# A change to a kernel

A Trainium2 kernel in raw Bass. Each change is traced through the code before it is run; then its result is given, and at the end why.

## The inputs

From the reference program:

~~~python
kernel_name = 'mk_adaln_d1_jaxref_r2_e56152'
_drawn_inputs = setup_inputs
def setup_inputs(seed: int=0):
    np.random.seed(seed)
    _w = jnp.asarray
    def _L0_attn_setup():
        import jax, jax.numpy as jnp
        import numpy as np
        EPS = 1e-12
        key = jax.random.key(seed)
        k1, k2 = jax.random.split(key)
        b, n, d = (4, 2048, 512)
        x = jax.random.normal(k1, (b, n, d), dtype=jnp.float32)
        W_qkva = jax.random.normal(k2, (3 * d, d), dtype=jnp.float32) * 0.02
        gamma = jnp.ones((d,), dtype=jnp.float32)
        return {'x': x, 'W_qkva': W_qkva, 'gamma': gamma}
    _L0_attn_in = _L0_attn_setup()
    def _L0_ffn_setup():
        import jax, jax.numpy as jnp
        import numpy as np
        BLOCK = 16
        _GRID = jnp.array([0.0, 0.5, 1.0, 1.5, 2.0, 3.0, 4.0, 6.0], dtype=jnp.float32)
        _MID = jnp.array([0.25, 0.75, 1.25, 1.75, 2.5, 3.5, 5.0], dtype=jnp.float32)
        def fp4_quant_dequant(x):
            shape = x.shape
            xb = x.reshape(shape[:-1] + (shape[-1] // BLOCK, BLOCK))
            scale = jnp.max(jnp.abs(xb), axis=-1, keepdims=True) / 6.0
            scale = jnp.maximum(scale, jnp.float32(1e-12))
            xn = xb / scale
            idx = jnp.searchsorted(_MID, jnp.abs(xn))
            q = _GRID[idx] * jnp.sign(xn) * scale
            return q.reshape(shape)
        def fp4_linear(x, w):
            xq = fp4_quant_dequant(x)
            wq = fp4_quant_dequant(w)
            return jnp.einsum('bsk,nk->bsn', xq, wq)
        key = jax.random.key(seed)
        k1, k2, k3, k4 = jax.random.split(key, 4)
        H, I = (512, 1408)
        x = jax.random.normal(k1, (4, 2048, H), dtype=jnp.float32)
        w_gate = jax.random.normal(k2, (I, H), dtype=jnp.float32) * 0.02
        w_up = jax.random.normal(k3, (I, H), dtype=jnp.float32) * 0.02
        w_down = jax.random.normal(k4, (H, I), dtype=jnp.float32) * 0.02
        return {'x': x, 'w_gate': w_gate, 'w_up': w_up, 'w_down': w_down}
    _L0_ffn_in = _L0_ffn_setup()
    _L0_c = _w((lambda *s: np.random.randn(*s).astype(np.float32) * 0.05)(2, 512))
    _L0_wmod = _w((lambda *s: np.random.randn(*s).astype(np.float32) * 0.05)(512, 6 * 512) * 512 ** (-0.5))
    _d = {'L0_attn_x': _L0_attn_in['x'], 'L0_attn_W_qkva': _L0_attn_in['W_qkva'], 'L0_attn_gamma': _L0_attn_in['gamma'], 'L0_ffn_w_gate': _L0_ffn_in['w_gate'], 'L0_ffn_w_up': _L0_ffn_in['w_up'], 'L0_ffn_w_down': _L0_ffn_in['w_down'], 'L0_c': _L0_c, 'L0_wmod': _L0_wmod}
    _x0 = _d['L0_attn_x']
    _d['L0_attn_x'] = jax.random.normal(jax.random.fold_in(jax.random.key(seed), 1), (2, 4096, 512), dtype=_x0.dtype)
    del _x0
    return _d
def setup_inputs(seed=0):
    import zlib
    import numpy as np
    out = dict(_drawn_inputs(seed))
    spreads = {'L0_attn_gamma': (1.0, 0.6)}
    factors = {'L0_ffn_w_gate': 2.689}
    for name, (base, spread) in spreads.items():
        noise = np.random.default_rng([zlib.crc32(name.encode()), seed]).standard_normal(out[name].shape)
        drawn = base * np.exp(spread * noise) if base else spread * noise
        out[name] = jnp.asarray(drawn.astype(out[name].dtype))
    for name, factor in factors.items():
        out[name] = (out[name] * factor).astype(out[name].dtype)
    return out
~~~

## The kernel

This version passes the check below. Parts that the changes do not touch are left out, as marked.

~~~python
from contextlib import ExitStack
import concourse.bass as bass
from concourse import mybir
ALU = mybir.AluOpType
ACT = mybir.ActivationFunctionType
AX = mybir.AxisListType
F32 = mybir.dt.float32
F16 = mybir.dt.float16
BF16 = mybir.dt.bfloat16
I32 = mybir.dt.int32
U16 = mybir.dt.uint16
P = 128
# ... lines 13 to 23 left out
def adaln_block_kernel(nc, x, w_qkva, gamma, w_gate, w_up, w_down, c, w_mod, out):
    B, S, D = x.shape
    F = w_gate.shape[0]
    KD = D // P
# ... lines 28 to 30 left out
    NG = S // GT
    NT = S // P
    CH = D // P
# ... lines 34 to 45 left out
    with ExitStack() as ctx:
        def sb(name, shape, dt=F32):
            return ctx.enter_context(nc.sbuf_tensor(name, shape, dt))
        def sem(name):
            return ctx.enter_context(nc.semaphore(name))
# ... lines 51 to 55 left out
        one_ca, sa, one_cb, sbb, gb = (sb(n, [P, B, D]) for n in ("one_ca", "sa", "one_cb", "sbb", "gb"))
        ident = sb("ident", [P, P])
        minus_half, minus_one, ln_eps, h_minus, spare = (
# ... lines 59 to 62 left out
        silu_c = sb("silu_c", [P, KD, B])
# ... lines 64 to 66 left out
        def col(name, n=1):
            if name not in cols:
                cols[name] = (sum(k for _, k in cols.values()), n)
            at, n = cols[name]
            assert at + n <= 56
            return small[:, at:at + n]
        arena = sb("arena", [P, ARENA])
        used = [0]
        def view(n):
            used[0] += n
            assert used[0] <= ARENA, used[0]
            return arena[:, used[0] - n:used[0]]
        bank = [ctx.enter_context(nc.psum_tensor(f"bank{n}", [P, 512], F32)) for n in range(8)]
        def wait(eng, s, value):
            if not (isinstance(value, int) and value <= 0):
                eng.wait_ge(s, value)
# ... lines 83 to 97 left out
        wmod = view(KD * 6 * D).rearrange("p (n k m) -> p n k m", n=6, k=KD)
        SLOT = (1, 0, 2, 4, 3, 5)
        used[0] = 0
        uT = [None, None]
        mix_bits = view(CH * GT).bitcast(U16).rearrange("p (h j m t) -> p h j m t", h=2, j=NJ, m=CH)
        decay = [view(GT) for _ in range(2)]
        w_s = view(NBF)
        w_r = view(NBF)
        uT[1] = view(KD * GT).bitcast(F16).rearrange("p (j h k t) -> p h j k t", h=2, j=NJ, k=KD)
        w_raw, w_pair = view(F), view(F)
        w_half = w_pair.bitcast(F16).rearrange("p (h n) -> p h n", h=2)
        w_step = w_pair.bitcast(BF16)[:, 0:F]
        mixT_bits = view(NJ * D).bitcast(U16).rearrange("p (h j c) -> p h j c", h=2, j=NJ)
        xr = view(NJ * D).rearrange("p (j d) -> p j d", j=NJ)
        assert used[0] <= KD * 6 * D
        used[0] = KD * 6 * D
# ... lines 114 to 122 stand in the diff
        u = view(NJ * D).rearrange("p (j d) -> p j d", j=NJ)
        raw_gate, raw_up = (t[:, :].bitcast(F32) for t in wgu_flat)
        raw_down = [t[:, :].bitcast(F32) for t in wd_flat]
        wq_nat = [t[:, 0:CH * D].rearrange("p (n k) -> p n k", n=CH) for t in (*raw_down, raw_up)]
# ... lines 127 to 134 left out
        silu_wide_ready, mix_row_ready, mix_row_copied = sem("silu_wide_ready"), sem("mix_row_ready"), sem("mix_row_copied")
        gamma_copied, ga_copied = sem("gamma_copied"), sem("ga_copied")
        ca0_ready, h0_ready, u0_loaded = sem("ca0_ready"), sem("h0_ready"), sem("u0_loaded")
        max_turned, max_diagonal, max_copied = sem("max_turned"), sem("max_diagonal"), sem("max_copied")
# ... lines 139 to 143 left out
        ffn_rows_kept, ffn_rows_loaded = sem("ffn_rows_kept"), sem("ffn_rows_loaded")
        mod_ready, mod_copied, row_ready = sem("mod_ready"), sem("mod_copied"), sem("row_ready")
        vec_turned = sem("vec_turned")
        ga_row_ready, ga_row_copied = sem("ga_row_ready"), sem("ga_row_copied")
        ga_turned, setup_step = sem("ga_turned"), sem("setup_step")
        max_ready, max_all = sem("max_ready"), sem("max_all")
# ... lines 150 to 171 left out
        NGA = B * NG
        q_bank, t_bank = bank[0:2], bank[6:8]
        kv_banks, a_banks = (bank[2], bank[3], bank[7]), (bank[4], bank[5], bank[6])
        TWO_BANKS = 2 * CH
        def turn_of(n):
            return n % 2 if n < TWO_BANKS else (n - TWO_BANKS) % 3
        def kv_bank(i, m):
            return kv_banks[turn_of(CH * i + m)]
        def a_bank(i, m):
            return a_banks[turn_of(CH * i + m)]
        def bank_free(n):
            return n - 1 if n < TWO_BANKS + 2 else 0 if n == TWO_BANKS + 2 else n - 2
# ... lines 184 to 195 stand in the diff
        def wmod_part(part):
            return wmod[:, SLOT.index(part)]
        def mod_row(part):
            return wmod_part(part)[0:B, 0, :]
        def keep_row(eng, n, kept):
            eng.dma_start(mod_dram[n], mod_row(ROWS[n][0])).then_inc(kept, 16)
        def spread_row(eng, n, loaded):
            eng.dma_start(ROWS[n][1][:, :, :], mod_dram[n].unsqueeze(0).broadcast_to([P, B, D])).then_inc(loaded, 16)
        ga_row = mod_row(2)
# ... lines 205 to 210 left out
        NW = KF + CH
        assert NW == NGA - 1
# ... lines 213 to 229 left out
        used[0] = KD * 6 * D
# ... lines 231 to 241 left out
        used[0] = ARENA - 3 * NJ * D
        gated = [view(D) for _ in range(2)]
        used[0] = ARENA - 2 * NJ * D
        h = [view(F) for _ in range(2)]
        x_res = [view(D) for _ in range(2)]
        used[0] = 0
# ... lines 248 to 250 left out
        BN, MEAN, VAR, RSTD, MR, SMAX, TWO_P, PH, DSC, HK = (slice(0, 6), slice(6, 7), slice(7, 8), slice(8, 9),
# ... lines 252 to 263 left out
        f_bn_ready, f_mv_ready, f_var_ready = sem("f_bn_ready"), sem("f_mv_ready"), sem("f_var_ready")
# ... lines 265 to 278 left out
        with nc.Block() as block:
            @block.sync
            def _(sp):
# ... lines 282 to 287 left out
                def load_modulation(part):
                    sp.dma_start(wmod_part(part), w_mod_part[part]).then_inc(wmod_loaded[part], 16)
                def load_maximum(raw, src, w):
                    sp.dma_start(raw.rearrange("p (n k) -> p n k", k=src.shape[1]),
                                 src.rearrange("(n p) k -> p n k", p=P)).then_inc(raw_loaded[w], 16)
                def load_halves(part):
                    for ks, loaded in ((slice(0, KD // 2), first_half_loaded[part]), (slice(KD // 2, KD), wmod_loaded[part])):
                        sp.dma_start(wmod_part(part)[:, ks], w_mod_part[part][:, ks]).then_inc(loaded, 16)
                sp.dma_start(xs[0], x_group[0]).then_inc(xs_loaded[0], 16)
# ... lines 297 to 314 stand in the diff
                sp.wait_ge(max_ready, 4)
                load_maximum(raw_up, w_up, 1)
                for half, raw in enumerate(raw_down):
                    load_maximum(raw, w_down[half * D // 2:(half + 1) * D // 2], 2)
                def turn_u(i, p):
                    wait(sp, q_ready, CH * (i - 1))
# ... lines 321 to 329 left out
                def turn_mix(i):
                    sp.wait_ge(mix_split, CH * (i + 1))
# ... lines 332 to 339 left out
                def load_weights(w):
                    if w < KF:
                        sp.dma_start(w_raw[:, 0:D], w_gate_tile[w]).then_inc(w_loaded, 16)
                        sp.dma_start(w_raw[:, D:2 * D], w_up_tile[w]).then_inc(w_loaded, 16)
                    elif w < NW:
# ... lines 345 to 353 stand in the diff
                def weight_turns(i, first, last):
                    for w in weights_near(i):
                        at = weight_at(w, LOW)
                        if at[0] == i and first <= at[1] <= last:
# ... lines 358 to 360 left out
                            for src, dst in w_turns(w):
                                sp.dma_start(dst, src, transpose=True).then_inc(wT_loaded, 16)
                def load_group(i):
                    if i < NGA:
# ... lines 365 to 373 left out
                def group(i, p, b, first, last):
# ... lines 375 to 384 left out
                    if i < NGA - 1:
                        turn_u(i + 1, 1 - p)
                        if i == NGA - 2:
                            sp.wait_ge(ssq_ready, NJ * NGA)
# ... lines 389 to 401 left out
                def turn_h(i, p):
                    wait(sp, down_ready, i - 1)
                    sp.nop(nofuse=True)
                    for half, done, loaded in ((0, h_hi_ready, hT_hi_loaded[p]), (1, h_lo_ready, hT_lo_loaded[p])):
                        sp.wait_ge(done, i + 1)
                        sp.nop(nofuse=True)
                        sp.dma_start(hT[p][:, half], h_half[p][:, half], transpose=True).then_inc(loaded, 16)
                def turn_last():
                    wait(sp, down_ready, LAST - 1)
                    sp.nop(nofuse=True)
                    for n, (c0, c1) in enumerate(H_PARTS):
                        for half, done in ((0, h_hi_ready), (1, h_lo_ready)):
                            sp.wait_ge(done, LAST + 1 + n)
                            sp.nop(nofuse=True)
                            sp.dma_start(hT[1][:, half, c0 // P:c1 // P, :], h_half[1][:, half, c0:c1],
                                         transpose=True).then_inc(last_loaded[n][half], 16)
# ... lines 418 to 446 left out
                sp.wait_ge(x1_ready, NJ * NGA)
                sp.dma_start(x1_group[NGA - 1], xr).then_inc(x1_stored, 16)
                for t in range(1, 3):
                    slot(t, t % 2)
                sp.wait_ge(x1_stored, 16 * NGA)
# ... lines 452 to 466 left out
            def _(pool):
                pool.memset(ident[:, :], 0.0).then_inc(ident_zero, 1)
# ... lines 469 to 474 left out
                def shifts(i, p):
                    pool.wait_ge(mv_ready, NJ * (i + 1))
                    pool.tensor_tensor(rstd[:, p, :], mv[:, p, :, 1], ln_eps[:, 0:NJ], ALU.add).then_inc(var_ready, 1)
# ... lines 478 to 483 left out
                def adaln(i, p, b):
                    for j in range(NJ if i else 0):
                        pool.wait_ge(xhat_ready, NJ * i + j + 1)
                        pool.tensor_tensor(u[:, j, :], u[:, j, :], one_ca[:, b, :], ALU.mult).then_inc(ca_ready, 1)
                        pool.wait_ge(ca_ready, NJ * (i - 1) + j + 1)
                        pool.tensor_tensor(u[:, j, :], u[:, j, :], sa[:, b, :], ALU.add).then_inc(h_ready, 1)
# ... lines 490 to 516 left out
                def add_x(i, js):
                    for j in js:
                        if j == 0:
                            pool.wait_ge(xr_loaded, 16 * (i + 1))
                        pool.wait_ge(mix_joined, NJ * i + j + 1)
                        pool.tensor_tensor(xr[:, j, :], mix_rows[j % 2], xr[:, j, :], ALU.add).then_inc(x1_ready, 1)
# ... lines 523 to 537 left out
                def ffn_shifts(i, p):
                    st = fst[:, p, :]
                    pool.wait_ge(f_mv_ready, i + 1)
                    pool.tensor_tensor(st[:, RSTD], st[:, VAR], ln_eps[:, 0:1], ALU.add).then_inc(f_var_ready, 1)
# ... lines 542 to 547 left out
                def ffn_adaln(i, p, b):
# ... lines 549 to 551 left out
                    pool.tensor_tensor(xn[p], xn[p], sbb[:, b, :], ALU.add).then_inc(f_adaln_ready, 1)
                def xq(i, p, b):
# ... lines 554 to 558 left out
                    pool.tensor_tensor(xn[p].rearrange("p (b k) -> p b k", k=BLOCK),
                                       xn[p].rearrange("p (b k) -> p b k", k=BLOCK),
                                       sn_x[p].unsqueeze(2).broadcast_to([P, NBX, BLOCK]), ALU.mult).then_inc(xq_ready, 1)
                def h_scales(i, p):
# ... lines 563 to 566 left out
                    pool.tensor_tensor(sn_h[p], s_h[p], fst[:, p, HK].broadcast_to([P, NBF]),
# ... lines 568 to 571 left out
                def ffn_add_x(i, p):
                    pool.wait_ge(gated_ready, i + 1)
                    wait(pool, x_res_loaded[p], 8 * (i - p) + 16)
                    pool.tensor_tensor(gated[p], gated[p], x_res[p], ALU.add).then_inc(x2_ready, 1)
                pool.wait_ge(ffn_rows_loaded, 16 * NROW)
# ... lines 577 to 582 left out
                add_x(NGA - 2, (0, 1))
                xq(1, 1, 0)
                add_x(NGA - 2, (2, 3))
                for i in range(2, 4):
# ... lines 587 to 596 stand in the diff
                        add_x(NGA - 1, (2, 3))
                        return
                    if b4 is not None:
# ... lines 600 to 609 left out
                ffn_add_x(LAST - 1, 0)
            @block.scalar
            def _(act):
# ... lines 613 to 628 stand in the diff
                    wait(act, u_lo_ready, NJ * i)
                    for j in js:
                        act.activation(u[:, j, :], xs[p][:, j, :], ACT.Identity, scale=rstd[:, p, j:j + 1],
                                       bias=shift[:, p, j:j + 1]).then_inc(xhat_ready, 1)
# ... lines 633 to 640 left out
                def u_hi(i, p):
                    act.wait_ge(rnorm_ready, i + 1)
                    wait_uT(act, i - 1)
                    for j in range(NJ):
                        act.activation(u_half[:, 0, j, :], u[:, j, :], ACT.Copy,
                                       scale=rnorm[:, p, j:j + 1]).then_inc(u_hi_ready, 1)
                def decays(i, m):
                    act.wait_ge(a_ready, CH * i + m + 1)
                    wait(act, mix_split, CH * i + m - 1)
                    act.activation(decay[m % 2], a_bank(i, m)[:, :], ACT.Sigmoid,
                                   scale=col("a_scale")).then_inc(decay_ready, 1)
                def split_mix(i, m):
                    act.wait_ge(mix_ready, CH * i + m + 1)
                    wait(act, mixT_loaded, 16 * i)
                    act.activation(mix_bits[:, :, :, m, :],
                                   decay[m % 2].bitcast(U16).rearrange("p (j t h) -> p h j t", j=NJ, h=2),
                                   ACT.Copy).then_inc(mix_split, 1)
                def join_mix(i, js):
                    act.wait_ge(mixT_loaded, 16 * (i + 1))
                    for j in js:
                        wait(act, x1_ready, NJ * i + j - 1)
                        act.activation(mix_rows[j % 2].bitcast(U16).rearrange("p (c h) -> p c h", h=2),
                                       mixT_bits[:, :, j, :].rearrange("p h c -> p c h"),
                                       ACT.Copy).then_inc(mix_joined, 1)
# ... lines 665 to 668 left out
                    act.activation(w_step[:, 0:n], w_raw[:, 0:n], ACT.Abs, scale=TO_STEP).then_inc(w_step_ready, 1)
                def w_hi(w):
                    act.wait_ge(w_dq_ready, w + 1)
# ... lines 672 to 683 stand in the diff
                    act.activation(wq_hi[:, k, part * D:(part + 1) * D], WQ_BANKS[n][:, :], ACT.Copy,
                                   scale=gamma_scale(part)[:, k:k + 1]).then_inc(wq_hi_ready, 1)
# ... lines 686 to 693 stand in the diff
                    wq_high(n)
                    if n == KD + 1:
                        decays(0, 1)
                def ffn_apply(i, p):
# ... lines 698 to 700 left out
                    act.activation(xn[p], xn_in[p], ACT.Identity, scale=fst[:, p, RSTD],
                                   bias=fst[:, p, MR]).then_inc(f_xhat_ready, 1)
# ... lines 703 to 706 left out
                def x_hi(i, p):
                    act.wait_ge(xq_ready, i + 1)
                    wait(act, xT_loaded[p], 8 * (i - p))
                    act.activation(x_half[p][:, 0, :], xn[p], ACT.Copy).then_inc(x_hi_ready, 1)
                def silu(i, p, b, n):
                    at, w = CHUNKS[n]
                    act.wait_ge(gate_ready, NC * i + n + 1)
                    if n == 0:
                        wait(act, h_lo_ready, i - 1)
                    act.activation(h[p][:, at:at + w], g_bank[n][:, 0:w], ACT.Silu,
                                   scale=col("gate_scale", B)[:, b:b + 1]).then_inc(silu_gate_ready, 1)
                def h_hi(i, p, n=0, cut=slice(0, F)):
                    act.wait_ge(hq_ready, i + 1 + n)
                    wait(act, hT_hi_loaded[p], 8 * (i - p))
                    act.activation(h_half[p][:, 0, cut], h[p][:, cut], ACT.Copy).then_inc(h_hi_ready, 1)
# ... lines 722 to 725 left out
                def group(i, p, b, first, last):
# ... lines 727 to 776 left out
                    if i + 2 < NGA:
# ... lines 778 to 785 left out
                split_mix(NGA - 1, 3)
                steps_of_x(2, 0)
                silu(0, 0, 0, 0)
                x_hi(2, 0)
                silu(0, 0, 0, 1)
                def tile(i, p, b, first, last, b3, b4):
                    if b == 0 and first:
# ... lines 793 to 800 stand in the diff
                        x_hi(3, 1)
                        return
                    if b == B - 1 and last:
                        for n in range(2):
                            silu(i, p, b, n + 1)
# ... lines 806 to 809 left out
                    silu(i, p, b, 1)
                    silu(i, p, b, 2)
# ... lines 812 to 814 left out
                    if not (b == B - 1 and last):
                        silu(i + 1, 1 - p, b + last, 0)
# ... lines 817 to 822 left out
            @block.tensor
            def _(pe):
                pe.wait_ge(ident_ready, 1)
# ... lines 826 to 842 stand in the diff
                    last.then_inc(mod_ready, 1)
                def turn_wq(n):
                    part, k = WQ_TILES[n]
                    pe.wait_ge(wq_loaded[part], 16)
                    wait(pe, wq_split, WQ_AFTER[n])
                    for m in range(CH):
                        last = pe.transpose(WQ_BANKS[n][:, m * P:(m + 1) * P], wq_nat[part][:, m, k * P:(k + 1) * P],
                                            ident[:, :])
                    last.then_inc(wq_turned, 1)
                def turn_maximum(space, part, ready, turned, n=4, done=4):
                    pe.wait_ge(ready, done)
                    pe.transpose(space[0:n, 0:P], part, ident[:, :]).then_inc(turned, 1)
                def spread_maximum(space, ready, all_ready, n=4, time=1):
                    pe.wait_ge(ready, time)
                    pe.matmul(space[:, P:P + n], ones[0:n, :], col("top_diagonal", 4)[0:n, 0:n],
                              start=True, stop=True).then_inc(all_ready, 1)
# ... lines 859 to 881 stand in the diff
                        last = pe.transpose(bank[3][:, 2 * P + m * B:2 * P + (m + 1) * B], ga_row[:, m * P:(m + 1) * P],
                                            ident[0:B, 0:B])
                    last.then_inc(ga_turned, 1)
                def product(i, p, m, part, dst, ready):
                    at = slice(part * D + m * P, part * D + (m + 1) * P)
                    n = 0
                    for k in range(KD):
                        for w, half in ((wq_hi, 0), (wq_hi, 1), (wq_lo, 0)):
                            last = pe.matmul(dst[:, :].rearrange("p (j t) -> p j t", j=NJ), w[:, k, at],
                                             uT[p][:, half, :, k, :],
                                             start=(n == 0), stop=(n == 3 * KD - 1))
                            n += 1
                    last.then_inc(ready, 1)
                def product_a(i, p, m):
                    if m == 0:
                        wait_uT(pe, i)
                    wait(pe, decay_ready, bank_free(CH * i + m))
                    if CH * i + m == TWO_BANKS + 2:
                        pe.wait_ge(wk_ready, 1)
                    product(i, p, m, 2, a_bank(i, m), a_ready)
                def product_kv(i, p, m):
                    wait(pe, state_ready, bank_free(CH * i + m))
                    product(i, p, m, 1, kv_bank(i, m), kv_ready)
                def product_q(i, p, m):
                    wait(pe, mix_ready, CH * i + m - 1)
# ... lines 907 to 936 stand in the diff
                        return
                    product_a(i, p, 0)
                    product_kv(i, p, 0)
                    product_q(i, p, 0)
                    product_a(i, p, 1)
# ... lines 942 to 948 stand in the diff
                        product_kv(i, p, m)
                        if i == 1 and m == 2:
                            spread_maximum(t_bank[0], wmax_diagonal, wmax_all)
                        product_q(i, p, m)
                groups(group)
                def ffn_product(i, p, n, part, dst, ready):
# ... lines 955 to 957 left out
                    for k in range(KD):
                        for half, wt in ((0, wgu_hi), (0, wgu_lo), (1, wgu_hi)):
                            last = pe.matmul(dst[n][:, 0:w], xT[p][:, half, k, :], wt[:, k, cut],
                                             start=(m == 0), stop=(m == 3 * KD - 1))
                            m += 1
                    last.then_inc(ready, 1)
# ... lines 964 to 969 left out
                def down(i, p):
# ... lines 971 to 979 left out
                    for k in range(KF):
                        last = pe.matmul(d_bank[p][:, :], hT[p][:, 1, k, :], wd_hi[:, k, :],
                                         start=False, stop=(k == KF - 1))
                    last.then_inc(down_ready, 1)
                def down_last():
                    pe.wait_ge(gated_ready, LAST - 1)
                    for n, (c0, c1) in enumerate(H_PARTS):
# ... lines 987 to 992 left out
                        for k in range(c0 // P, c1 // P):
                            last = pe.matmul(d_bank[1][:, :], hT[1][:, 1, k, :], wd_hi[:, k, :],
                                             start=False, stop=(k == KF - 1))
                    last.then_inc(down_ready, 1)
                pe.wait_ge(wT_loaded, 16 * W_TURNS * KF)
                pe.wait_ge(mix_ready, CH * NGA - 1)
                def tile(i, p, b, first, last, b3, b4):
                    gate_up(i, p, 0)
                    if isinstance(i, int) and i == 0:
                        pe.wait_ge(mix_ready, CH * NGA)
# ... lines 1003 to 1011 left out
            def _(dve):
                step = [0]
                def then(ins):
                    step[0] += 1
                    ins.then_inc(setup_step, 1)
                    dve.wait_ge(setup_step, step[0])
                def diagonal(space, turned, ready, n=4, time=1):
                    dve.wait_ge(turned, time)
                    then(dve.tensor_reduce(col("top_row")[0:n, :], space[0:n, 0:P], AX.X, ALU.max))
                    dve.tensor_scalar(col("top_diagonal", 4)[0:n, 0:n], ident[0:n, 0:n], col("top_row")[0:n, :], None,
                                      ALU.mult).then_inc(ready, 1)
# ... lines 1023 to 1029 left out
                        dve.bn_aggr(mv[:, p, j, :], bn[:, p, j, :]).then_inc(mv_ready, 1)
                def u_lo(i, p, js=range(NJ)):
                    for j in js:
# ... lines 1033 to 1045 stand in the diff
                    then(dve.scalar_tensor_tensor(tmp, g, 0.25, tmp, ALU.max, ALU.max))
                    then(dve.tensor_scalar(g, g, 0.0, 2.0, ALU.is_ge, ALU.mult))
# ... lines 1048 to 1055 stand in the diff
                dve.tensor_reduce(col("part_max", 4)[:, 3:4], gamma_col[:, :], AX.X, ALU.max,
                                  apply_absolute_value=True).then_inc(max_ready, 1)
                stats(0, 0)
                dve.wait_ge(bn_ready, NJ)
                mean_var(0, 0)
                def part_maximum(n, part):
                    dve.wait_ge(wq_loaded[part], 16)
                    dve.tensor_reduce(col("part_max", 4)[:, n:n + 1], wq_nat[part], AX.XY, ALU.max,
                                      apply_absolute_value=True).then_inc(max_ready, 1)
                def scale_gamma(top, dst):
                    then(dve.tensor_scalar(col("bound"), top, col("top_max", 4)[:, 3:4], 1e-30, ALU.mult, ALU.max))
                    then(dve.tensor_scalar(col("two_over_p").bitcast(I32), col("bound").bitcast(I32), EXPONENT, EXPONENT,
# ... lines 1068 to 1070 left out
                def product_scale(dst):
                    then(dve.tensor_scalar(col("p").bitcast(I32), col("bound").bitcast(I32), EXPONENT, None,
                                           ALU.bitwise_and))
                    then(dve.tensor_scalar(dst, col("p"), 2.0 ** -(X_BITS + U_BITS), None, ALU.mult))
                def wq_low(n):
                    part, k = WQ_TILES[n]
                    at = slice(part * D, (part + 1) * D)
# ... lines 1078 to 1088 stand in the diff
                part_maximum(2, 2)
                diagonal(bank[0], max_turned, max_diagonal, 2)
                dve.wait_ge(max_all, 1)
                dve.tensor_copy(col("top_max", 4)[:, 2:4], bank[0][:, P:P + 2]).then_inc(max_copied, 1)
                dve.wait_ge(max_copied, 1)
                scale_gamma(col("top_max", 4)[:, 2:3], col("gamma_a", KD))
                u_lo(0, 0)
                product_scale(col("a_scale"))
                dve.wait_ge(gamma_scaled, 1)
                for n in range(KD):
                    wq_low(n)
                part_maximum(0, 1)
                dve.wait_ge(ga_turned, 1)
                dve.tensor_copy(ga[:, :, :], bank[3][:, 2 * P:2 * P + CH * B].rearrange("p (c b) -> p c b", b=B)).then_inc(
# ... lines 1103 to 1109 stand in the diff
                dve.tensor_copy(col("top_max", 4)[:, 0:2], bank[3][:, P:P + 2]).then_inc(max_copied, 1)
                dve.wait_ge(max_copied, 2)
                then(dve.tensor_reduce(col("top_row"), col("top_max", 4)[:, 0:2], AX.X, ALU.max))
# ... lines 1113 to 1120 left out
                for _ in range(2):
                    then(dve.tensor_scalar(ga[:, :, :], ga[:, :, :], col("qkva_scale"), None, ALU.mult))
                def weight_max(w, raw):
                    dve.wait_ge(raw_loaded[min(w, 2)], 16 if w < 2 else 32)
                    dve.tensor_reduce(col("part_max", 4)[:, w:w + 1], raw, AX.X, ALU.max,
# ... lines 1126 to 1128 left out
                    then(dve.tensor_copy(col("top_max", 4), t_bank[0][:, P:P + 4]))
                    then(dve.tensor_tensor(col("top_max", 4)[:, 2:3], col("top_max", 4)[:, 2:3], col("top_max", 4)[:, 3:4], ALU.max))
# ... lines 1131 to 1137 left out
                def finish_modulation():
                    dve.wait_ge(ffn_rows_loaded, 16 * NROW)
# ... lines 1140 to 1156 left out
                def mix(i, p, b, m, first):
                    dve.wait_ge(decay_ready, CH * i + m + 1)
                    dve.wait_ge(kv_ready, CH * i + m + 1)
                    if not first:
                        dve.wait_ge(carry_ready, CH * (i - 1) + m + 1)
                    dve.tensor_tensor_scan(state[m % 2], decay[m % 2], kv_bank(i, m)[:, :],
                                           0.0 if first else carry[:, m:m + 1],
                                           ALU.mult, ALU.add).then_inc(state_ready, 1)
                    dve.wait_ge(state_ready, CH * i + m + 1)
                    dve.tensor_copy(carry[:, m:m + 1], state[m % 2][:, GT - 1:GT]).then_inc(carry_ready, 1)
                    dve.wait_ge(q_ready, CH * i + m + 1)
# ... lines 1168 to 1187 left out
                def w_round(w):
                    n = w_width(w)
                    dve.wait_ge(w_step_ready, w + 1)
                    dve.scalar_tensor_tensor(w_raw[:, 0:n], w_step[:, 0:n], MAGIC, w_raw[:, 0:n], ALU.max,
                                             ALU.add).then_inc(w_t_ready, 1)
# ... lines 1193 to 1199 left out
                def ffn_stats(i, p):
                    st = fst[:, p, :]
                    wait(dve, x_in_loaded[p], 8 * (i - p) + 16)
                    wait(dve, f_xhat_ready, i - 1)
                    dve.bn_stats(st[:, BN], xn_in[p]).then_inc(f_bn_ready, 1)
                def ffn_mean_var(i, p):
                    dve.bn_aggr(fst[:, p, 6:8], fst[:, p, BN]).then_inc(f_mv_ready, 1)
# ... lines 1207 to 1224 left out
                def x_magic(i, p):
                    dve.wait_ge(xq_step_ready, i + 1)
                    dve.scalar_tensor_tensor(t_x, step_x, MAGIC, xn[p], ALU.max, ALU.add).then_inc(xq_sum_ready, 1)
# ... lines 1228 to 1282 left out
                def h_magic(i, p, n=0, cut=WHOLE):
                    dve.wait_ge(hq_step_ready, i + 1 + n)
                    dve.scalar_tensor_tensor(t_h[:, cut], step_h[:, cut], MAGIC, h[p][:, cut], ALU.max,
                                             ALU.add).then_inc(hq_sum_ready, 1)
# ... lines 1287 to 1308 left out
                def first_stats(i):
                    ffn_stats(i, i % 2)
                    dve.wait_ge(f_bn_ready, i + 1)
                    ffn_mean_var(i, i % 2)
# ... lines 1313 to 1316 left out
                def group(i, p, b, first, last):
                    more, two_more = i + 1 < NGA, i + 2 < NGA
# ... lines 1319 to 1321 left out
                                if weight_at(w, name) == (i, at):
                                    step(w)
                    if i == 0:
# ... lines 1325 to 1335 stand in the diff
                        return
                    if i == 1:
                        dve.wait_ge(ffn_rows_kept, 16 * NROW)
# ... lines 1339 to 1378 left out
                dve.wait_ge(wT_loaded, 16 * W_TURNS * (NGA - 1))
# ... lines 1380 to 1405 left out
                hidden(0, 0, 0, 1)
                def tile(i, p, b, first, last, b3, b4):
# ... lines 1408 to 1423 stand in the diff
                        h_lo(0, 0)
                        x_lo(3, 1)
                        return
                    if b == B - 1 and last:
# ... lines 1428 to 1435 left out
                    if b4 is not None:
                        ffn_stats(i + 4, p)
# ... lines 1438 to 1440 left out
                    if b4 is not None:
                        ffn_mean_var(i + 4, p)
# ... lines 1443 to 1464 left out
                dve.tensor_tensor(gated[1], gated[1], x_res[1], ALU.add).then_inc(last_x2_ready, 1)
# ... lines 1466 to 1486 left out
~~~

## The check

Each version is built for the chip and then run in the instruction-level simulator with its race detector on. The run must end, and the outputs must be finite and agree with the reference within bounds. A version can fail by a data race, a semaphore race, a deadlock, NaN or inf, wrong values, a read of memory that it has not written, or a refusal by the build. The simulator fills memory that was never written with NaN and refuses most reads of bytes that still belong to an earlier tile.

## Change 1, to the kernel above

~~~diff
--- before.py
+++ after.py
@@ -114,9 +114,9 @@
         xs = [None, view(NJ * D).rearrange("p (j d) -> p j d", j=NJ)]
         u_half = view(NJ * D).bitcast(F16).rearrange("p (j h d) -> p h j d", h=2, j=NJ)
         uT[0] = view(KD * GT).bitcast(F16).rearrange("p (j h k t) -> p h j k t", h=2, j=NJ, k=KD)
-        silu_wide = view(B * KD * P).rearrange("p (b k m) -> p b k m", b=B, k=KD)
+        silu_wide = view(KD * P).rearrange("p (k b m) -> p k b m", b=B, k=KD)
         ga_size = view(CH * B).rearrange("p (c b) -> p c b", b=B)
-        used[0] -= B * KD * P + CH * B
+        used[0] -= KD * P + CH * B
         state = [view(GT) for _ in range(2)]
         mix_rows = [view(D) for _ in range(2)]
         xs[0] = view(NJ * D).rearrange("p (j d) -> p j d", j=NJ)
@@ -184,12 +184,13 @@
         WARM = 3
         ROWS = ((4, one_cb, 1.0), (3, sbb, 0.0), (5, gb, 0.0))
         NROW = len(ROWS)
-        ROW_BANK = (t_bank[0], t_bank[1], t_bank[0])
+        ROW_BANK = (bank[0], bank[1], t_bank[0])
         WQ_TILES = [(part, k) for part in (2, 1, 0) for k in range(KD)]
-        WQ_BANKS = [bank[n] for n in (5, 6, 7, 4, 1, 0, 6, 7, 1, 0, 6, 7)]
-        WQ_AFTER = (0, 0, 0, 0, 0, 0, 2, 3, 5, 6, 7, 8)
-        MIX_ROWS = ((1, 0, one_ca, 1.0, bank[0]), (0, 0, sa, 0.0, bank[1]), (1, 1, one_ca, 1.0, bank[3]),
-                    (0, 1, sa, 0.0, bank[2]))
+        WQ_BANKS = [bank[n] for n in (5, 6, 7, 4, 2, 0, 6, 7, 1, 0, 6, 7)]
+        WQ_AFTER = (0, 0, 0, 0, 0, 0, 2, 3, 0, 6, 7, 8)
+        MIX_ROWS = ((1, one_ca, bank[0]), (0, sa, bank[1]))
+        HALF = P // B
+        EARLY = 2
         NWQ = len(WQ_TILES)
         def gamma_scale(part):
             return col("gamma_a", KD) if part == 2 else gamma_col
@@ -297,18 +298,21 @@
                 load_halves(1)
                 load_halves(0)
                 w_qkva_part = w_qkva.rearrange("(s n p) k -> s p n k", p=P, s=3)
-                for part in (2, 1, 0):
+                def load_qkva(part):
                     sp.dma_start(wq_nat[part], w_qkva_part[part]).then_inc(wq_loaded[part], 16)
-                load_modulation(2)
+                load_qkva(2)
+                for part in (2, 4, 3):
+                    load_modulation(part)
+                load_qkva(1)
                 for j in range(NJ):
                     sp.wait_ge(u_lo_ready, j + 1)
                     sp.nop(nofuse=True)
                     sp.dma_start(uT[0][:, :, j].rearrange("p h k t -> p (h k) t"),
                                  u_half[:, :, j, :].rearrange("p h d -> p (h d)"), transpose=True).then_inc(u0_loaded, 16)
+                load_qkva(0)
                 sp.dma_start(xs[1], x_group[1]).then_inc(xs_loaded[1], 16)
                 load_maximum(raw_gate, w_gate, 0)
-                for part in (4, 3, 5):
-                    load_modulation(part)
+                load_modulation(5)
                 sp.wait_ge(ssq_ready, NJ)
                 sp.dma_start(xs[0], x_group[2]).then_inc(xs_loaded[0], 16)
                 sp.wait_ge(wq_turned, NWQ)
@@ -345,9 +349,11 @@
                         sp.dma_start(w_raw[:, 0:D], w_down_tile[w - KF][:, 0:D]).then_inc(w_loaded, 16)
                         sp.dma_start(w_raw[:, D:F], w_down_tile[w - KF][:, D:F]).then_inc(w_loaded, 16)
                 def ffn_rows():
-                    for n in range(NROW):
-                        sp.wait_ge(row_ready, n + 1)
+                    for n in range(EARLY):
+                        sp.wait_ge(mod_copied, n + 1)
                         keep_row(sp, n, ffn_rows_kept)
+                    sp.wait_ge(row_ready, 1)
+                    keep_row(sp, EARLY, ffn_rows_kept)
                     sp.wait_ge(ffn_rows_kept, 16 * NROW)
                     for n in range(NROW):
                         spread_row(sp, n, ffn_rows_loaded)
@@ -587,10 +593,10 @@
                     ffn_shifts(i, i - 2)
                     ffn_adaln(i, i - 2, 0)
                 xq(2, 0, 0)
-                add_x(NGA - 1, (0, 1))
                 def tile(i, p, b, first, last, b3, b4):
                     if b == 0 and first:
                         h_scales(0, 0)
+                        add_x(NGA - 1, (0, 1))
                         ffn_shifts(4, 0)
                         ffn_adaln(4, 0, 0)
                         xq(3, 1, 0)
@@ -613,16 +619,27 @@
                 act.wait_ge(vec_turned, 1)
                 act.activation(silu_c[:, :, :].rearrange("p k b -> p b k"),
                                bank[3][:, 0:B * KD].rearrange("p (b k) -> p b k", b=B), ACT.Silu).then_inc(silu_ready, 1)
-                def copy_mix_row(n):
-                    _, b, row, add, space = MIX_ROWS[n]
+                def copy_mix_row(n, b):
+                    _, row, space = MIX_ROWS[n]
                     act.wait_ge(mix_row_ready, n + 1)
+                    src = space[b * HALF:(b + 1) * HALF, :]
+                    for half in range(2):
+                        out = row[half * HALF:(half + 1) * HALF, b, :]
+                        if n == 0:
+                            act.activation(out, src, ACT.Identity, bias=spare[b * HALF:(b + 1) * HALF, 3:4]).then_inc(mix_row_copied, 1)
+                        else:
+                            act.activation(out, src, ACT.Copy).then_inc(mix_row_copied, 1)
+                def copy_early_row(n):
+                    part, _, add = ROWS[n]
+                    act.wait_ge(mod_ready, n + 1)
                     if add:
-                        act.activation(row[:, b, :], space[:, :], ACT.Identity, bias=spare[:, 3:4]).then_inc(mix_row_copied, 1)
+                        act.activation(mod_row(part), ROW_BANK[n][0:B, :], ACT.Identity,
+                                       bias=spare[0:B, 3:4]).then_inc(mod_copied, 1)
                     else:
-                        act.activation(row[:, b, :], space[:, :], ACT.Copy).then_inc(mix_row_copied, 1)
+                        act.activation(mod_row(part), ROW_BANK[n][0:B, :], ACT.Copy).then_inc(mod_copied, 1)
                 def copy_ga_row():
                     act.wait_ge(ga_row_ready, 1)
-                    act.activation(ga_row, bank[3][0:B, :], ACT.Copy).then_inc(ga_row_copied, 1)
+                    act.activation(ga_row, bank[2][0:B, :], ACT.Copy).then_inc(ga_row_copied, 1)
                 def apply(i, p, js=range(NJ)):
                     act.wait_ge(shift_ready, i + 1)
                     wait(act, xs_loaded[p], 8 * (i - p) + 16)
@@ -672,12 +689,13 @@
                     n = w_width(w)
                     act.activation(w_half[:, 0, 0:n], w_raw[:, 0:n], ACT.Copy).then_inc(w_hi_ready, 1)
                 apply(0, 0, (0,))
-                copy_mix_row(0)
+                copy_mix_row(0, 0)
                 apply(0, 0, (1, 2, 3))
-                copy_mix_row(1)
+                copy_mix_row(1, 0)
                 squares(0, 0)
-                copy_mix_row(2)
+                copy_mix_row(0, 1)
                 u_hi(0, 0)
+                copy_ga_row()
                 def wq_high(n):
                     part, k = WQ_TILES[n]
                     act.wait_ge(wq_turned, n + 1)
@@ -686,8 +704,9 @@
                 act.wait_ge(gamma_scaled, 1)
                 for n in range(KD):
                     wq_high(n)
-                copy_mix_row(3)
-                copy_ga_row()
+                copy_mix_row(1, 1)
+                copy_early_row(0)
+                copy_early_row(1)
                 decays(0, 0)
                 act.wait_ge(gamma_scaled, 2)
                 for n in range(KD, NWQ):
@@ -793,8 +812,8 @@
                         silu(0, 0, 0, 2)
                         join_mix(NGA - 1, (0, 1))
                         steps_of_h(0, 0)
+                        silu(1, 1, 0, 0)
                         steps_of_x(3, 1)
-                        silu(1, 1, 0, 0)
                         ffn_apply(4, 0)
                         join_mix(NGA - 1, (2, 3))
                         h_hi(0, 0)
@@ -826,17 +845,16 @@
                 pe.wait_ge(c_loaded, 32)
                 pe.transpose(bank[3][:, 0:NV], vec_rows[:, :], ident[0:NV, 0:NV]).then_inc(vec_turned, 1)
                 def mix_row(n):
-                    part, b, _, _, space = MIX_ROWS[n]
+                    part, _, space = MIX_ROWS[n]
                     pe.wait_ge(first_half_loaded[part], 16)
                     for k in range(KD):
                         if k == KD // 2:
                             pe.wait_ge(wmod_loaded[part], 16)
-                        last = pe.matmul(space[:, :], silu_wide[:, b, k, :], wmod_part(part)[:, k, :],
+                        last = pe.matmul(space[:, :], silu_wide[:, k].rearrange("p b m -> p (b m)"), wmod_part(part)[:, k, :],
                                          start=(k == 0), stop=(k == KD - 1))
                     last.then_inc(mix_row_ready, 1)
                 def ffn_row(n):
                     pe.wait_ge(wmod_loaded[ROWS[n][0]], 16)
-                    wait(pe, mod_copied, n - 1)
                     for k in range(KD):
                         last = pe.matmul(ROW_BANK[n][0:B, :], silu_c[:, k, :], wmod_part(ROWS[n][0])[:, k, :],
                                          start=(k == 0), stop=(k == KD - 1))
@@ -859,23 +877,24 @@
                 pe.wait_ge(silu_wide_ready, 1)
                 pe.wait_ge(gamma_copied, 1)
                 for _ in range(WARM):
-                    pe.matmul(bank[0][:, :], ident[:, :], silu_wide[:, 0].rearrange("p k m -> p (k m)"), start=True, stop=True)
+                    pe.matmul(bank[0][:, :], ident[:, :], silu_wide.rearrange("p k b m -> p (k b m)"), start=True, stop=True)
                 mix_row(0)
                 mix_row(1)
                 for n in range(KD):
                     turn_wq(n)
-                mix_row(2)
-                pe.wait_ge(mix_row_copied, 2)
-                turn_maximum(bank[0], col("part_max", 4)[:, 2:4], max_ready, max_turned, 2, 2)
-                turn_wq(KD)
-                spread_maximum(bank[0], max_diagonal, max_all, 2)
-                mix_row(3)
-                pe.wait_ge(mix_row_copied, 3)
                 pe.wait_ge(wmod_loaded[2], 16)
                 for k in range(KD):
-                    last = pe.matmul(bank[3][0:B, :], silu_c[:, k, :], wmod_part(2)[:, k, :],
+                    last = pe.matmul(bank[2][0:B, :], silu_c[:, k, :], wmod_part(2)[:, k, :],
                                      start=(k == 0), stop=(k == KD - 1))
                 last.then_inc(ga_row_ready, 1)
+                turn_maximum(bank[3], col("part_max", 4)[:, 2:4], max_ready, max_turned, 2, 2)
+                spread_maximum(bank[3], max_diagonal, max_all, 2)
+                pe.wait_ge(mix_row_copied, 6)
+                ffn_row(0)
+                pe.wait_ge(ga_row_copied, 1)
+                turn_wq(KD)
+                pe.wait_ge(mix_row_copied, 8)
+                ffn_row(1)
                 def turn_ga():
                     pe.wait_ge(ga_row_copied, 1)
                     for m in range(CH):
@@ -907,30 +926,30 @@
                     product(i, p, m, 0, q_bank[m % 2], q_ready)
                 def group(i, p, b, first, last):
                     if i == 0:
+                        pe.wait_ge(max_copied, 1)
                         turn_ga()
+                        pe.wait_ge(mod_copied, 1)
+                        for n in range(KD + 1, 2 * KD):
+                            turn_wq(n)
                         pe.wait_ge(wq_split, KD)
                         product_a(0, 0, 0)
                         pe.wait_ge(ga_copied, 1)
                         turn_maximum(bank[3], col("part_max", 4)[:, 0:2], max_ready, max_turned, 2, 4)
-                        pe.wait_ge(max_copied, 1)
-                        for n in range(KD + 1, 2 * KD):
-                            turn_wq(n)
+                        pe.wait_ge(mod_copied, 2)
+                        turn_wq(2 * KD)
                         spread_maximum(bank[3], max_diagonal, max_all, 2, 2)
                         product_a(0, 0, 1)
                         product_a(0, 0, 2)
-                        turn_wq(2 * KD)
                         product_a(0, 0, 3)
                         for n in range(2 * KD + 1, NWQ):
                             turn_wq(n)
-                        pe.wait_ge(mix_row_copied, 4)
                         product_kv(0, 0, 0)
                         pe.wait_ge(wq_split, NWQ)
                         product_q(0, 0, 0)
                         pe.wait_ge(max_copied, 2)
                         product_kv(0, 0, 1)
                         product_q(0, 0, 1)
-                        for n in range(NROW):
-                            ffn_row(n)
+                        ffn_row(EARLY)
                         for m in range(2, CH):
                             product_kv(0, 0, m)
                             product_q(0, 0, m)
@@ -942,7 +961,7 @@
                     product_kv(i, p, 1)
                     product_q(i, p, 1)
                     if i == 1:
-                        pe.wait_ge(mod_copied, NROW)
+                        pe.wait_ge(row_ready, 1)
                         turn_maximum(t_bank[0], col("part_max", 4), wmax_ready, wmax_turned)
                     for m in range(2, CH):
                         product_a(i, p, m)
@@ -1033,13 +1052,11 @@
                         dve.wait_ge(u_hi_ready, NJ * i + j + 1)
                         dve.scalar_tensor_tensor(u_half[:, 1, j, :], u[:, j, :], rnorm[:, p, j:j + 1], u_half[:, 0, j, :],
                                                  ALU.mult, ALU.subtract).then_inc(u_lo_ready, 1)
-                def copy_row(n):
-                    part, _, add = ROWS[n]
-                    dve.wait_ge(mod_ready, n + 1)
-                    dve.tensor_scalar(mod_row(part), ROW_BANK[n][0:B, :], add, None, ALU.add).then_inc(mod_copied, 1)
-                    dve.wait_ge(mod_copied, n + 1)
-                    if part == 5:
-                        keep_away(mod_row(part), wmod_part(part)[0:B, 1, :])
+                def copy_last_row():
+                    part, _, add = ROWS[EARLY]
+                    dve.wait_ge(mod_ready, EARLY + 1)
+                    then(dve.tensor_scalar(mod_row(part), ROW_BANK[EARLY][0:B, :], add, None, ALU.add))
+                    keep_away(mod_row(part), wmod_part(part)[0:B, 1, :])
                     dve.sem_inc(row_ready, 1)
                 def keep_away(g, tmp):
                     then(dve.tensor_scalar(tmp, g, -1.0, None, ALU.mult))
@@ -1048,8 +1065,8 @@
                     then(dve.scalar_tensor_tensor(g, g, -1.0, tmp, ALU.add, ALU.mult))
                 dve.wait_ge(vec_turned, 1)
                 dve.wait_ge(silu_ready, 1)
-                dve.tensor_copy(silu_wide, silu_c[:, :, :].rearrange("p k b -> p b k").unsqueeze(3).broadcast_to(
-                    [P, B, KD, P])).then_inc(silu_wide_ready, 1)
+                dve.tensor_copy(silu_wide, silu_c[:, :, :].unsqueeze(3).broadcast_to(
+                    [P, KD, B, HALF])).then_inc(silu_wide_ready, 1)
                 dve.tensor_copy(gamma_col[:, :], bank[3][:, B * KD:NV]).then_inc(gamma_copied, 1)
                 then(dve.memset(ones, 1.0))
                 dve.wait_ge(gamma_copied, 1)
@@ -1078,11 +1095,11 @@
                     dve.wait_ge(wq_hi_ready, n + 1)
                     dve.scalar_tensor_tensor(wq_lo[:, k, at], WQ_BANKS[n][:, :], gamma_scale(part)[:, k:k + 1],
                                              wq_hi[:, k, at], ALU.mult, ALU.subtract).then_inc(wq_split, 1)
-                dve.wait_ge(mix_row_copied, 1)
+                dve.wait_ge(mix_row_copied, 2)
                 for j in range(NJ):
                     dve.wait_ge(xhat_ready, j + 1)
                     dve.tensor_tensor(u[:, j, :], u[:, j, :], one_ca[:, 0, :], ALU.mult).then_inc(ca0_ready, 1)
-                dve.wait_ge(mix_row_copied, 2)
+                dve.wait_ge(mix_row_copied, 4)
                 for j in range(NJ):
                     dve.wait_ge(ca0_ready, j + 1)
                     dve.tensor_tensor(u[:, j, :], u[:, j, :], sa[:, 0, :], ALU.add).then_inc(h0_ready, 1)
@@ -1103,7 +1120,7 @@
                     ga_copied, 1)
                 part_maximum(1, 0)
                 dve.wait_ge(ga_copied, 1)
-                dve.wait_ge(mix_row_ready, 4)
+                dve.wait_ge(mix_row_ready, 2)
                 keep_away(ga[:, :, :], ga_size)
                 diagonal(bank[3], max_turned, max_diagonal, 2, 2)
                 dve.wait_ge(max_all, 2)
@@ -1325,11 +1342,9 @@
                         mix(0, 0, 0, 0, True)
                         weight_max(0, raw_gate)
                         mix(0, 0, 0, 1, True)
-                        copy_row(0)
-                        copy_row(1)
                         u_lo(1, 1)
+                        copy_last_row()
                         stats_mean_var(2, 0)
-                        copy_row(2)
                         weight_max(1, raw_up)
                         mix(0, 0, 0, 2, True)
                         mix(0, 0, 0, 3, True)
@@ -1408,16 +1423,16 @@
                     if b == 0 and first:
                         hidden(0, 0, 0, 2)
                         h_max(0, 0)
-                        ffn_stats(4, 0)
                         h_scale(0, 0)
                         h_recip(0, 0)
                         h_largest(0, 0)
                         h_power(0, 0)
-                        ffn_mean_var(4, 0)
                         h_y(0, 0)
                         normalise_x(3, 1)
                         h_magic(0, 0)
+                        ffn_stats(4, 0)
                         hidden(1, 1, 0, 0)
+                        ffn_mean_var(4, 0)
                         h_round(0, 0)
                         h_quantised(0, 0)
                         round_x(3, 1)
~~~

### Trace

1. The diff, hunk by hunk.
 - `silu_wide` shrinks to [P, KD, B, 64]; `ga_size` moves with it in the arena.
 - `ROW_BANK`, `WQ_BANKS`, `WQ_AFTER` and `MIX_ROWS` change; `HALF`, `EARLY` are new.
 - SP: the loads of `w_qkva` parts and modulation parts 2, 4, 3 are reordered. `ffn_rows` waits on `mod_copied` 1, 2, then `row_ready` 1.
 - Pool: `add_x(NGA - 1, (0, 1))` moves behind `h_scales(0, 0)`.
 - ACT: `copy_mix_row(n, b)` issues two half copies; `copy_early_row` is new; `copy_ga_row` reads `bank[2]` and comes earlier; `silu(1, 1, 0, 0)` moves.
 - PE: two `mix_row`s instead of four, the ga product in `bank[2]`, the first maximum in `bank[3]`, `ffn_row(0)` and `ffn_row(1)` early in `bank[0]`, `bank[1]`; group 0 is reordered, group 1 waits on `row_ready`.
 - DVE: `copy_last_row`, the new broadcast into `silu_wide`, waits on `mix_row_copied` 2 and 4 and on `mix_row_ready` 2, and moved FFN statistics.

2. Shapes of `silu_wide`. KD = 4, B = 2, P = 128: `view(KD * P)` has 512 floats, so m = 64 = HALF. The source `silu_c` is [P, KD, B], and `unsqueeze(3).broadcast_to([P, KD, B, HALF])` matches. The stationary operand `silu_wide[:, k]` flattens to [P, 128], with output partitions 0–63 for batch 0 and 64–127 for batch 1. The warm-up operand flattens to 512 columns, one bank. The shapes agree.

3. Does the smaller view collide with `state`? `silu_wide` occupies exactly `state[0]`, and `ga_size` the first 8 columns of `state[1]`. PE's last read of `silu_wide` is `mix_row(1)`, and DVE waits `mix_row_ready` 2 before `keep_away(ga, ga_size)` and the later mixes. Those users of `state` are on DVE too, behind the completion waits of `then`. This one closes.

4. Counts of `mix_row_copied`. ACT issues (0,0), (1,0), (0,1), (1,1) with two increments each: 2, 4, 6, 8. DVE's wait of 2 covers `one_ca` for batch 0 and its wait of 4 covers `sa` for batch 0. PE's wait of 6 covers both readings of `bank[0]`, and 8 covers both readings of `bank[1]`. Each copy moves 64 partitions starting at 0 or 64, and the bias has the input's partitions. ACT is strict FIFO by the Trainium skill's page "TensorE: Matmul & The Clock Gate", so batch 1 rows precede the later `xhat_ready` increments that `adaln` awaits.

5. The ga row. PE writes `bank[2][0:B]` after `wmod_loaded[2]` and increments `ga_row_ready`; ACT reads `bank[2][0:B, :]` and increments `ga_row_copied`; PE waits for that before `turn_wq(KD)`, whose bank is `WQ_BANKS[4]` = `bank[2]`. Writer, reader and reuse agree.

6. The first maximum, PE side. The new lines are `turn_maximum(bank[3], col("part_max", 4)[:, 2:4], max_ready, max_turned, 2, 2)` and `spread_maximum(bank[3], max_diagonal, max_all, 2)`. The transpose lands in `bank[3][0:2, 0:128]`, the spread in `bank[3][:, 128:130]`. `bank[3]` was read for `silu_c` and `gamma_col` before PE passed `silu_wide_ready` and `gamma_copied`, so that write is ordered.

7. The DVE side. After `part_maximum(2, 2)`, the lines between the hunks are unaltered: `diagonal(bank[0], max_turned, max_diagonal, 2)`, `dve.wait_ge(max_all, 1)`, and `dve.tensor_copy(col("top_max", 4)[:, 2:4], bank[0][:, P:P + 2]).then_inc(max_copied, 1)`. The hunk before ends with the `h0_ready` loop, and the hunk after begins at `ga_copied`. Does anything redirect these to `bank[3]`? No: both name `bank[0]` literally. DVE therefore reads mix row data, or FFN row data, instead of the maxima.

8. Who writes `bank[0]` around those reads? PE follows the spread with `pe.wait_ge(mix_row_copied, 6)` and then `ffn_row(0)`, whose target is `ROW_BANK[0]` = `bank[0]`, partitions 0–1, all 512 columns. Its other wait is `wmod_loaded[4]`, a load; the removed `wait(pe, mod_copied, n - 1)` would have been -1 there and empty.
 The DVE copy reads `bank[0][:, 128:130]` on all partitions after `max_all` 1, an increment PE makes before `ffn_row(0)`. Read before write would need PE to wait on `max_copied` 1; that wait stands only in `group(0)`, after `ffn_row(0)`. Write before read would need DVE to wait on `mod_ready`; its first such wait is in `copy_last_row`. `mix_row_copied` 6 comes from ACT's copy after `squares(0, 0)`, which does not await DVE's `max_copied`. Both orders are open, on the same bytes of partitions 0–1, columns 128–129.

9. Is the first DVE read, in `diagonal`, ordered? `then` waits for the reduce to complete and `max_diagonal` follows it, and PE waits `max_diagonal` before its spread and so before `ffn_row(0)`. That read only takes wrong data. The copy of `top_max` is the unordered one. The skill's PSUM page adds that two engines in one bank and quadrant at once is a collision, even without shared bytes.

10. Consequence for values, were the order to be lucky. `bank[0]` columns 128–129 hold modulation sums that differ between the two 64-partition halves and are no maxima. `scale_gamma` builds `gamma_a` and `product_scale` builds `a_scale` from them, so operand and output scales could disagree between partitions. This would be a value fault behind the race.

11. Remaining places. `turn_wq(5..7)` uses banks 0, 6, 7; bank 0 is reused after `mod_copied` 1, when ACT has read `ffn_row(0)`. `turn_wq(8)` uses `bank[1]` after `mod_copied` 2. `copy_last_row` reads `t_bank[0]` after `mod_ready` 3, and group 1 waits `row_ready` before its transpose there. `ffn_rows` waits on single-source counters 1, 2, 1. No cycle appears: ACT reaches `copy_ga_row` after `u_hi(0, 0)`, and its PE producer needs only loads and earlier mix rows. The moved tile lines on Pool and ACT keep their own waits; the omitted lines of `hidden` and the steps are not judged.

12. Weighing. The unchanged DVE lines on `bank[0]` against the moved PE producer give an unordered read and write on every schedule, met in setup before any output. Wrong scales follow only afterwards. The forecast is a data race on `bank[0]`, between DVE's `top_max` copy and PE's `ffn_row(0)`.

Verdict before the run: it fails with a data race (chance of passing: 4 in 100).

### Result

The version failed with a data race.

~~~text
PsumBankConflict: PSUM bank conflict (core 0): DVE READ(bank0) and the earlier PE WRITE(bank0) both use PSUM bank 0, partitions 0-31, and nothing orders them: the earlier instruction is PE instruction #38 and engine DVE is only synchronized with PE instructions through #34.
Prior Instruction I-3780 :  PE Matmult out=[dt.float32@bank0_set:[[512, 2], [1, 512]]] in=[dt.float32@arena_set+7680:[[24576, 128], [1, 512]], dt.float32@silu_c_set+6:[[8, 128], [1, 2]]] start_tensor_calc=False stop_tensor_calc=True tile_size=(128, 32) tile_position=(0, 0)  update:S[mod_ready]++1
Current Instruction I-8724 : DVE TensorCopy wait:S[max_all]>=1 out=[dt.float32@small_set+24:[[56, 128], [1, 2]]] in=[dt.float32@bank0_set+128:[[512, 128], [1, 2]]]  update:S[max_copied]++1
~~~

## Trying a fix

Steps 7 and 8 found it: DVE's `top_max` copy (I-8724, after `max_all` 1) still reads bank0, while PE #38 (I-3780, `ffn_row(0)`) writes it; DVE knows PE only through #34. `diagonal` names `bank[0]` too, so both must follow the producer to `bank[3]`.

~~~diff
--- before.py
+++ after.py
@@ -1105,7 +1105,7 @@
                     dve.tensor_tensor(u[:, j, :], u[:, j, :], sa[:, 0, :], ALU.add).then_inc(h0_ready, 1)
                 part_maximum(2, 2)
-                diagonal(bank[0], max_turned, max_diagonal, 2)
+                diagonal(bank[3], max_turned, max_diagonal, 2)
                 dve.wait_ge(max_all, 1)
-                dve.tensor_copy(col("top_max", 4)[:, 2:4], bank[0][:, P:P + 2]).then_inc(max_copied, 1)
+                dve.tensor_copy(col("top_max", 4)[:, 2:4], bank[3][:, P:P + 2]).then_inc(max_copied, 1)
                 dve.wait_ge(max_copied, 1)
                 scale_gamma(col("top_max", 4)[:, 2:3], col("gamma_a", KD))
~~~

Both DVE reads now take what PE wrote in `bank[3]`. The next PE writer there, `turn_ga`, waits `max_copied` 1, so the copy is ordered before it. `bank[0]` keeps only ACT readers before `ffn_row(0)`, covered by `mix_row_copied` 6. No count changes. Bank 2's reuse by `product_kv(0, 0, 0)` follows `wq_split` 8 through `turn_wq(11)`. The residual risk is a second fault, likely in left-out lines; a pass is expected. Chance of passing: 88 in 100.

The patched version failed with a data race.

~~~text
RaceCondition: Single-core race (core 0)
READ(arena) without proper synchronization with prior op WRITE(arena) which is DVE instruction #612, but this READ is only synchronized with DVE instructions through #609.
Prior Instruction I-9974 : DVE BNStats wait:S[f_xhat_ready]>=3 out=[dt.float32@arena_set+17568:[[24576, 128], [1, 6]]] in=[dt.float32@arena_set+12288:[[24576, 128], [1, 512]]]  update:S[f_bn_ready]++1
Current Instruction I-9978 : DVE BNStatsAggregate out=[dt.float32@arena_set+17574:[[24576, 128], [1, 2]]] in=[dt.float32@arena_set+17568:[[24576, 128], [1, 6]]]  update:S[f_mv_ready]++1
  F
~~~

### A second try, on top of the first

The first fault is gone: no bank conflict is reported, and another that it hid now shows. DVE #612, I-9974, is `ffn_stats(4, 0)`: its wait is `f_xhat_ready` 3 = i - 1 and it writes six statistics at arena+17568. I-9978 is `ffn_mean_var(4, 0)`, which reads those six with no wait, while DVE is synchronized with itself only through #609. Change 1 moved the pair behind `h_scale` to `h_power`, whose own waits likely used to cover the statistics; now only `hidden(1, 1, 0, 0)` stands between, and it evidently does not cover #612. The Trainium skill's page "VectorE: DVE Perf Modes" says the drain does not make a same-engine read-after-write safe. A repair needs completion of `ffn_stats(4, 0)`, the fifth increment of `f_bn_ready`; `first_stats` waits i + 1 likewise. Waiting at the moved call keeps the new order.

~~~diff
--- before.py
+++ after.py
@@ -1433,4 +1433,5 @@
                         ffn_stats(4, 0)
                         hidden(1, 1, 0, 0)
+                        dve.wait_ge(f_bn_ready, 5)
                         ffn_mean_var(4, 0)
                         h_round(0, 0)
~~~

The wait of 5 makes `bn_aggr` follow the completed `bn_stats`. The instruction that raises the count precedes the wait on DVE and needs nothing after it, so no deadlock arises. The count assumes one `ffn_stats` call for each of tiles 0 to 3, likely through `first_stats` in left-out lines. Later `tile` calls are unaltered. The other moved lines on Pool and ACT could still hide a fault, which keeps some doubt, but a pass is likely. Chance of passing: 86 in 100.

The patched version passed the check.

The run confirms that the two patched places together pass the check; the patched version was not run on a chip. The patch cures both faults. It gives up no part of the change: the bank names only follow the producer, and the wait asks for a result that the next instruction reads. That `h_scale` to `h_power` covered the statistics before, and that `ffn_stats` ran once for each of tiles 0 to 3, are guesses at left-out lines. The printed lines show no other place to mend.

## Why change 1 failed

For PSUM, the rule is that two engines' accesses to one bank and quadrant must be ordered. It comes from the message, and the Trainium skill's PSUM page states it for the hardware. In the passing kernel the first maximum was in `bank[0]` on both sides, and PE's next write there, `turn_wq(KD + 1)`, stood behind `max_copied` 1. A chip could give wrong values even without a collision, since the code scales by modulation sums in place of maxima.

The second fault falls under another rule: a Vector instruction that reads what an earlier Vector instruction wrote needs that one's completion, for which program order does not stand in. The message asks for it. The stale reads that the skill's VectorE page reports were measured with nothing between the two instructions, and one Vector instruction between them removed them; here `hidden(1, 1, 0, 0)` stands between, so harm on a chip is not shown. In the passing kernel four calls, `h_scale`, `h_recip`, `h_largest` and `h_power`, stood between the statistics and their aggregation; likely their waits gave that order.

The trace in hindsight. The forecast was right. Steps 7 and 8 decided it, and both hold: the literal `bank[0]` on DVE, and no wait on either side between the copy and `ffn_row(0)`. The wrong scales of step 10 were not tested alone, and the patched version lacks them through the same lines. Step 11 left the bodies of `hidden` and the steps unjudged and passed over the DVE move of the FFN statistics. The first try's run showed that this was a second race, hidden behind the first: the new order of `ffn_stats(4, 0)` and `ffn_mean_var(4, 0)` had lost whatever ordered them. The first try expected a pass and left its doubt to left-out lines, although the moved calls are printed in the diff.

To carry over. When a change moves a PSUM producer to another bank, check that the consumer's lines on the other engine name the new bank, and that whoever takes over the old bank waits for its last reader. When it changes what stands between a producer and its consumer on the Vector engine, check that a wait for the producer's completion, or an explicit drain, still stands between them.
